# A change to a kernel

A Trainium2 kernel in Tile. Each change is traced through the code before it is run; then its result is given, and at the end why.

## The inputs

From the reference program:

~~~python
kernel_name = 'mk_conv_attn_hybrid_d2_conv_nhwc96_2d6478'
~~~

The reference program's inputs, by name, type and shape:

~~~text
x: float32 [32, 56, 56, 96]
L0_conv_Wr: float32 [96, 4]
L0_conv_br: float32 [4]
L0_conv_Wpw: float32 [4, 96, 384]
L0_conv_bpw: float32 [4, 384]
L0_conv_Wdw: float32 [4, 3, 3, 384]
L0_conv_bdw: float32 [4, 384]
L0_conv_Wpwl: float32 [4, 384, 96]
L0_conv_bpwl: float32 [4, 96]
L0_conv_g1: float32 [384]
L0_conv_b1: float32 [384]
L0_conv_m1: float32 [384]
L0_conv_v1: float32 [384]
L0_conv_g2: float32 [384]
L0_conv_b2: float32 [384]
L0_conv_m2: float32 [384]
L0_conv_v2: float32 [384]
L0_conv_g3: float32 [96]
L0_conv_b3: float32 [96]
L0_conv_m3: float32 [96]
L0_conv_v3: float32 [96]
L1_attn_w1: float32 [192, 96]
L1_attn_bn1_gamma: float32 [192]
L1_attn_bn1_beta: float32 [192]
L1_attn_bn1_mean: float32 [192]
L1_attn_bn1_var: float32 [192]
L1_attn_r: float32 [192, 192]
L1_attn_i: float32 [192, 192]
L1_attn_rb: float32 [192]
L1_attn_ib: float32 [192]
L1_attn_w2: float32 [96, 192]
L1_attn_bn2_gamma: float32 [96]
L1_attn_bn2_beta: float32 [96]
L1_attn_bn2_mean: float32 [96]
L1_attn_bn2_var: float32 [96]
L1_ffn_W1: float32 [384, 96]
L1_ffn_b1: float32 [384]
L1_ffn_W2: float32 [96, 384]
L1_ffn_b2: float32 [96]
~~~

## The kernel

This version passes the check below. Parts that the changes do not touch are left out, as marked.

~~~python
from contextlib import ExitStack
import numpy as np
import concourse.bass as bass
import concourse.tile as tile
from concourse import mybir
from concourse._compat import with_exitstack
from concourse.masks import make_identity
F32 = mybir.dt.float32
F16 = mybir.dt.float16
E5M2 = mybir.dt.float8e5
AF = mybir.ActivationFunctionType
ALU = mybir.AluOpType
AX = mybir.AxisListType
NE = 4
C = 96
M = 384
NC3 = M // 128
S = 56
N = S * S
CH = 192
K1 = S // 2 + 1
NQ = S // 2
PA = 4 * K1
KR = 2 * K1
PB = 2 * S
NS = 4
SW = S // NS
SQ = SW // 2
T = SW * S
TH = T // 2
BW = 8
TB = BW * S
G = 4
WAVES = (
# ... lines 35 to 37 left out
ON_VECTOR = (((2, 0, 4),), ((2, 4, 3), (1, 4, 2)))
TURN = {at: q for p in WAVES for wave in p for q, at in enumerate(wave)}
NPE = 2
GK = 8
GROUPS = [(0, 16), (16, 13)]
NKIND = 3
NSTK = 9 * NC3 + 2 * NC3 + 1
NMIX = NSTK + NPE * (G - 1)
EPS_CONV = 1e-3
EPS_ATTN = 1e-5
EPS_LN = 1e-5
ROWS = {}
# ... lines 50 to 56 left out
NROWS = _at
VECS = {}
# ... lines 59 to 66 left out
NVECS = _at
PE, DVE, ACT, POOL, SP = "PE", "DVE", "ACT", "POOL", "SP"
class Stream:
    def __init__(self, name, priority, gen, ready):
        self.name, self.priority, self.gen, self.ready = name, priority, gen, ready
        self.engine, self.after, self.takes = None, (), {}
    def wants(self, asked):
        if isinstance(asked, str):
            asked = (asked,)
        self.engine = asked[0]
        self.after = list(asked[1]) if len(asked) > 1 else []
        takes = asked[2] if len(asked) > 2 else ()
        if isinstance(takes, int):
            takes = ("ps",) * takes
        elif isinstance(takes, str):
            takes = (takes,)
        self.takes = {tag: takes.count(tag) for tag in takes}
class Plan:
    TAIL = {PE: 0.2, DVE: 0.12, ACT: 0.14, POOL: 0.1, SP: 0.0}
    def __init__(self, **buffers):
        self.free = dict.fromkeys((PE, DVE, ACT, POOL, SP), 0.0)
        self.now = self.ready = 0.0
        self.events = {}
        self.streams = []
        self.buffers = {tag: [0.0] * n for tag, n in buffers.items()}
        self.busy = dict.fromkeys(self.free, 0.0)
        self.port = {DVE: (0.0, 0.0), POOL: (0.0, 0.0)}
        self.gap = (0.0, 0.0)
    def tick(self, engine, us, port=False):
        start = max(self.free[engine], self.ready)
        if port:
            lo, hi = self.port[POOL if engine == DVE else DVE]
            if lo <= start < hi:
                start = hi
            self.port[engine] = (start, start + us)
        self.free[engine] = start + us
        self.now = max(self.now, start + us + self.TAIL[engine])
        self.busy[engine] += us
    def done(self, *key, late=0.0):
        self.events[key] = self.now + late
    def release(self, tag="ps", at=None):
        self.buffers[tag].append(self.now if at is None else at)
        self.buffers[tag].sort()
    def release_after(self, n, used):
        used.append(self.now)
        if len(used) == n:
            self.release(at=max(used))
    def idle(self):
        (lo, hi), self.gap = self.gap, (0.0, 0.0)
        return hi - lo
    def spawn(self, name, priority, gen):
        stream = Stream(name, priority, gen, self.now)
        self.streams.append(stream)
        self._advance(stream)
    def _advance(self, stream):
        engine = stream.engine
        try:
            stream.wants(next(stream.gen))
        except StopIteration:
            self.streams.remove(stream)
        same = engine == stream.engine and engine != DVE
        stream.ready = self.free[engine] if same else self.now
    def run(self):
        while self.streams:
            best = None
            for stream in self.streams:
                if any(len(self.buffers[tag]) < n for tag, n in stream.takes.items()):
                    continue
                ready = stream.ready
                missing = False
                for key in stream.after:
                    at = self.events.get(key)
                    if at is None:
                        missing = True
                        break
                    ready = max(ready, at)
                if missing:
                    continue
                for tag, n in stream.takes.items():
                    ready = max(ready, self.buffers[tag][n - 1])
                key = (max(ready, self.free[stream.engine]), stream.priority, ready)
                if best is None or key < best[0]:
                    best = key, ready, stream
            if best is None:
                raise RuntimeError(
                    "no stream can go on: "
                    + "; ".join(
                        f"{s.name} {[k for k in s.after if k not in self.events]} {s.takes}"
                        for s in self.streams
                    )
                )
            _, ready, stream = best
            has = self.free[PE]
            for tag, n in stream.takes.items():
                has = max(has, self.buffers[tag][n - 1])
                del self.buffers[tag][:n]
            self.gap = (has, ready) if stream.engine == PE else (0.0, 0.0)
            self.now = self.ready = ready
            self._advance(stream)
def _size(ap):
    return int(np.prod(ap.shape[1:]))
class Engine:
    def __init__(self, plan, engine, namespace, port=False):
        self.plan, self.engine, self.namespace, self.port = plan, engine, namespace, port
        self.loaded = []
    @property
    def behind(self):
        self.plan.ready = max(self.plan.ready, self.plan.now)
        return self
# ... lines 176 to 223 left out
):
    nc = tc.nc
    NB = x.shape[0]
    plan = None
    cp = ctx.enter_context(tc.tile_pool(name="const", bufs=1))
    psp = ctx.enter_context(tc.tile_pool(name="ps", bufs=4, space=bass.MemoryType.PSUM))
    dram = ctx.enter_context(tc.tile_pool(name="dram", bufs=2, space=bass.MemoryType.DRAM))
    def const(shape, dt, name):
        return cp.tile(shape, dt, tag=name, name=name)
    def psum(name):
        ps = psp.tile([128, 1024], F32, tag="ps", name=name)
        if plan is not None:
            for _ in range(min(40, int((plan.idle() - 0.3) / 0.19))):
                nc.tensor.matmul(ps[:PB, 0:PB], dftb_s, dftb_s, start=True, stop=True)
        return ps
    xpad = [const([C, (S + 2) * S], F32, f"x_{i}") for i in range(min(3, NB))]
    xs = [xpad[b % 3][:, S : S + N] for b in range(NB)]
    for b in range(min(3, NB)):
        nc.gpsimd.memset(xpad[b][:, 0:S], 0.0)
        nc.gpsimd.memset(xpad[b][:, S + N :], 0.0)
    wr_s = const([C, NE], F32, "wr_s")
    nc.sync.dma_start(wr_s, wr)
    nc.sync.dma_start(xs[0], x[0])
    prep = tc.tile_pool(name="prep", bufs=1)
    pp = prep.__enter__()
    row_s = pp.tile([128, NROWS], F32, tag="row_s", name="row_s")
    nc.sync.dma_start(row_s, rows.partition_broadcast(128))
    wpw_s = const([C, NE, M], F32, "wpw_s")
    nc.sync.dma_start(wpw_s, wpw)
    vec_s = const([128, NVECS], F32, "vec_s")
    nc.sync.dma_start(vec_s, vecs)
    stk_s = const([128, NMIX, NE + 1], F32, "stk_s")
    nc.sync.dma_start(stk_s[:, 0:NSTK, 0:NE], stk)
    wpwl_s = const([128, NE, NC3, C], F32, "wpwl_s")
    nc.sync.dma_start(wpwl_s, wpwl)
    w1c = const([C, CH], F32, "w1c")
    nc.sync.dma_start(w1c, w1t)
    dfta_s = const([PB, NQ, PA], F32, "dfta_s")
    nc.sync.dma_start(dfta_s, dfta)
    dftb_s = const([PB, PB], F32, "dftb_s")
    nc.sync.dma_start(dftb_s, dftb)
    w2_s = const([128, NKIND, 2, C], F32, "w2_s")
    nc.gpsimd.memset(w2_s, 0.0)
    nl_s = const([128, 4, NKIND], F32, "nl_s")
    lo = VECS["rd"][0]
    in_vecs = vecs[:, lo : lo + 8].rearrange("p (n h) -> p n h", h=2)
    for kind in range(NKIND):
        at = 128 * kind
        while at < 128 * kind + 128:
            ch, p = at % CH, at - 128 * kind
            h, c = divmod(ch, C)
            n = min(C - c, 128 - p)
            nc.sync.dma_start(w2_s[p : p + n, kind, at // CH, :], w2t[c : c + n, h, :])
            nc.sync.dma_start(nl_s[p : p + n, :, kind], in_vecs[c : c + n, :, h])
            at += n
    dftc_s = const([PB, PB], F32, "dftc_s")
    nc.sync.dma_start(dftc_s, dftc)
    dftd_s = const([PA, NQ, PB], F32, "dftd_s")
    nc.sync.dma_start(dftd_s, dftd)
    ident = const([128, 128], F32, "ident")
    make_identity(nc, ident)
    ident32 = const([128, 32], F32, "ident32")
    nc.vector.tensor_add(ident32, ident[:, 0:32], ident[:, 32:64])
    nc.vector.tensor_add(ident32, ident32, ident[:, 64:96])
    nc.vector.tensor_add(ident32, ident32, ident[:, 96:128])
    ident8 = const([PB, PB], E5M2, "ident8")
    nc.vector.tensor_copy(ident8, ident[:PB, :PB], saturate=False)
    ones = const([C, 128], F32, "ones")
    nc.gpsimd.memset(ones, 1.0)
    eps_ln = const([128, 1], F32, "eps_ln")
    nc.gpsimd.memset(eps_ln, EPS_LN)
    def vec(name):
        lo, hi = VECS[name]
        return vec_s[:, lo:hi]
    def turned(q):
        return (slice(32 * q, 128), slice(0, 128 - 32 * q)), (slice(0, 32 * q), slice(128 - 32 * q, 128))
# ... lines 300 to 304 left out
    nshift = const([128, CH], F32, "nshift")
# ... lines 306 to 312 left out
    def row(name, p=128):
        lo, hi = ROWS[name]
        return row_s[:p, lo:hi]
    def bn_scale(to, gamma, var, eps):
        nc.vector.tensor_scalar_add(to, var, eps)
        nc.scalar.activation(to, to, AF.Sqrt)
        nc.vector.reciprocal(to, to)
        nc.vector.tensor_mul(to, to, gamma)
# ... lines 321 to 324 left out
    s1row = pp.tile([C, M], F32, tag="s1row", name="s1row")
    bn_scale(s1row, row("g1", C), row("v1", C), EPS_CONV)
    s3row = pp.tile([128, C], F32, tag="s3row", name="s3row")
    bn_scale(s3row, row("g3"), row("v3"), EPS_CONV)
    sarow = pp.tile([128, CH], F32, tag="sarow", name="sarow")
    bn_scale(sarow, row("ag"), row("av"), EPS_ATTN)
    scrow = pp.tile([128, C], F32, tag="scrow", name="scrow")
# ... lines 332 to 336 left out
    for kind in range(NKIND):
        for j in range(2):
            nc.vector.tensor_mul(w2_s[:, kind, j, :], w2_s[:, kind, j, :], scrow)
    mean_m = pp.tile([C, C], F32, tag="mean_m", name="mean_m")
    nc.gpsimd.memset(mean_m, 1.0 / C)
    center_m = pp.tile([C, C], F32, tag="center_m", name="center_m")
# ... lines 343 to 350 left out
    for h, (at, n) in enumerate(((0, 128), (128, CH - 128))):
# ... lines 352 to 370 left out
    def bn_shift(to, beta, mean, scale, tag):
        tmp = pp.tile(list(mean.shape), F32, tag=tag, name=tag)
        nc.vector.tensor_mul(tmp, mean, scale)
        nc.vector.tensor_sub(to, beta, tmp)
# ... lines 375 to 381 left out
    for q in range(1, G):
        for to, at in turned(q):
            nc.sync.dma_start(
                stk_s[to, NSTK + NPE * (q - 1) : NSTK + NPE * q, :],
                stk_s[at, 10 * NC3 : 10 * NC3 + NPE, :],
            )
    f1 = pp.tile([C, M], F32, tag="f1", name="f1")
    nc.sync.dma_start(f1, fw1t)
    nc.vector.tensor_copy(fw1, f1, saturate=False)
    f2 = pp.tile([128, NC3, C], F32, tag="f2", name="f2")
    nc.sync.dma_start(f2, fw2t)
    nc.vector.tensor_copy(fw2, f2, saturate=False)
    q1 = pp.tile([128, NC3], E5M2, tag="q1", name="q1")
    nc.vector.tensor_copy(q1, vec("fb1"), saturate=False)
    nc.vector.tensor_copy(fb1, q1)
    q2 = pp.tile([128, 1], E5M2, tag="q2", name="q2")
    nc.vector.tensor_copy(q2, vec("fb2"), saturate=False)
    nc.vector.tensor_copy(fb2, q2)
    prep.__exit__(None, None, None)
    mixp = ctx.enter_context(tc.tile_pool(name="mix", bufs=2))
    sp = ctx.enter_context(tc.tile_pool(name="strip", bufs=1))
    diag = [[const([128, 9, 32], F32, f"diag_{i}_{c}") for c in range(NPE)] for i in range(2)]
    hp = [const([128, G * BW + 2, S + 2], F32, f"hp_{c}") for c in range(NC3)]
    for t in hp:
        nc.gpsimd.memset(t, 0.0)
    g2 = const([PB, max(nk + nk % 2 for _, nk in GROUPS), CH], F32, "g2")
    nc.gpsimd.memset(g2, 0.0)
    h2 = [const([128, G * TB], F32, f"h2_{c}") for c in range(NC3)]
    def slots(ps, p, n, width, used):
        return ps[:p, 0 : n * width].rearrange("p (n w) -> p n w", w=width)[:, :, 0:used]
    def halves(ps, p, n=TH):
        return slots(ps, p, 2, 512, n)
    def as_halves(ap):
        return ap.rearrange("p (j t) -> p j t", j=2)
    plan = Plan(ps=4, mir=2, zo=1, h16=4)
    V, W, A, P, Q = (
        Engine(plan, DVE, nc.vector), Engine(plan, DVE, nc.vector, True), Engine(plan, ACT, nc.scalar),
        Engine(plan, POOL, nc.gpsimd), Engine(plan, SP, nc.sync),
    )
    def mm(to, lhsT, rhs, start=True, stop=True, share=1):
        n, m = _size(to), _size(lhsT)
        if rhs.dtype == F32:
            us = 2 * max(0.00084 * n + 0.004, 0.00088 * m)
        else:
            us = 0.00042 * n + 0.004
        plan.tick(PE, us / share)
        nc.tensor.matmul(to, lhsT, rhs, start=start, stop=stop)
    def transpose(to, ap, eye):
        plan.tick(PE, 0.083)
        nc.tensor.transpose(to, ap, eye)
    def arrives(nbytes, *key):
        plan.done(*key, late=1.4 + nbytes / 220e3)
    mixed, small_of, wk2s, gds, yds, zs = {}, {}, {}, {}, {}, {}
    def loads():
        for b in range(NB):
            yield SP, [("out", b - 3, s) for s in range(NS) if b >= 3]
            if b:
                Q.dma_start(xs[b], x[b])
            arrives(4 * C * N if b else 0, "x", b)
    def mixing():
        for b in range(NB):
            yield DVE, [("x", b)] + [("x1", b - 2, s) for s in range(NS) if b >= 2]
            pooled = mixp.tile([C, 1], F32, tag="pooled", name=f"pooled_{b}")
            V.tensor_reduce(pooled, xs[b], AX.X, ALU.add)
            pool_b = mixp.tile([C, 128], F32, tag="pool_b", name=f"pool_b_{b}")
            V.behind.tensor_scalar(pool_b, ones, pooled, 1.0 / N, ALU.mult, ALU.mult)
            rw = mixp.tile([128, NE + 1], F32, tag="rw", name=f"rw_{b}")
            yield POOL
            P.memset(rw[:, NE : NE + 1], 1.0)
            yield PE, (), 1
            ps = psum(f"ps_rw_{b}")
            mm(ps[:, 0:NE], pool_b, wr_s)
            yield DVE
            V.tensor_add(rw[:, 0:NE], ps[:, 0:NE], br_s)
            plan.release()
            yield ACT
            A.activation(rw[:, 0:NE], rw[:, 0:NE], AF.Sigmoid)
            yield DVE
            wk = mixp.tile([C, M], F32, tag="wk", name=f"wk_{b}")
            V.tensor_scalar_mul(wk, wpw_s[:, 0, :], rw[:C, 0:1])
            for e in range(1, NE):
                W.behind.scalar_tensor_tensor(wk, wpw_s[:, e, :], rw[:C, e : e + 1], wk, ALU.mult, ALU.add)
            yield DVE
            by = rw.rearrange("p (k e) -> p k e", k=1)
            prod = mixp.tile([128, NMIX, NE + 1], F32, tag="prod", name=f"prod_{b}", bufs=1)
            W.tensor_mul(prod, stk_s, by.to_broadcast([128, NMIX, NE + 1]))
            small = mixp.tile([128, NMIX], F32, tag="small", name=f"small_{b}")
            V.behind.tensor_reduce(small, prod, AX.X, ALU.add)
            mixed[b] = wk
            small_of[b] = small
            plan.done("wk", b)
            for c in range(NPE):
                plan.spawn("diagonals", 3, diagonals(b, c))
            yield DVE
            wk2 = mixp.tile([128, NC3, C], F32, tag="wk2", name=f"wk2_{b}")
            V.tensor_scalar_mul(wk2, wpwl_s[:, 0], rw[:, 0:1])
            for e in range(1, NE):
                W.behind.scalar_tensor_tensor(wk2, wpwl_s[:, e], rw[:, e : e + 1], wk2, ALU.mult, ALU.add)
            yield SP
            wk2s[b] = [wk2]
            for q in range(1, G):
                wk2q = mixp.tile([128, NPE, C], F32, tag=f"wk2_{q}", name=f"wk2_{b}_{q}")
                for to, at in turned(q):
                    Q.dma_start(wk2q[to], wk2[at, 0:NPE])
                wk2s[b].append(wk2q)
            arrives(4 * 3 * 128 * NPE * C, "wk2", b)
    def diagonals(b, c):
        yield POOL, [("dwt", b - 2, 1, 0)] * (b >= 2)
        taps = small_of[b][:, 9 * c : 9 * c + 9].rearrange("p (t k) -> p t k", k=1)
        P.tensor_mul(
            diag[b % 2][c],
            ident32.rearrange("p (k j) -> p k j", k=1).to_broadcast([128, 9, 32]),
            taps.to_broadcast([128, 9, 32]),
        )
        plan.done("diag", b, c)
    def parts_of_all():
        for b in range(NB):
            for p in range(2):
                yield b, p, ((b, 0) if p else (b - 1, 1)) if (b, p) != (0, 0) else None
    def readers(b, p, c):
        on_pe = [("dwt", b, p, i) for i, w in enumerate(WAVES[p]) if c in [at[0] for at in w]]
        return on_pe + [("dwv", b, p, c)] * (c in [at[0] for at in ON_VECTOR[p]])
    def expansion():
        for b, p, before in parts_of_all():
            xb = xpad[b % 3]
            for c in (2, 0, 1):
                for part, (at, ns) in enumerate((((0, (9, 9)), (18, (8, 8))), ((0, (8, 8)), (16, (9,))))[p]):
                    yield PE, [("wk", b)] + (readers(*before, c) if before else []), 1
                    wk = mixed[b]
                    ps = psum(f"ps_pw_{b}_{p}_{c}_{part}")
                    for j, n in enumerate(ns):
                        lo = (G * BW * p + at + j * n) * S
                        mm(
                            ps[:, 512 * j : 512 * j + n * S],
                            wk[:, 128 * c : 128 * c + 128],
                            xb[:, lo : lo + n * S],
                        )
                    plan.spawn("evac pw", 5, expanded(b, p, c, part, at, ns, ps))
            plan.done("exp", b, p)
    def expanded(b, p, c, part, at, ns, ps):
        yield ACT
        k, n = len(ns), ns[0]
        A.activation(
            hp[c][:, at : at + k * n, 1 : S + 1].rearrange("p (j w) h -> p j w h", j=k),
            slots(ps, 128, k, 512, n * S).rearrange("p j (w h) -> p j w h", h=S),
            AF.Relu,
            bias=small_of[b][:, 9 * NC3 + c : 9 * NC3 + c + 1],
        )
        plan.release()
        if part == p:
            yield POOL
            P.memset(hp[c][:, 25 * p, :], 0.0)
        plan.done("hp", b, p, c, part)
    def convolved_tensor():
        for b, p, before in parts_of_all():
            for i, wave in enumerate(WAVES[p]):
                needs = [("prj", *before)] if before else []
                for c in {c for c, _ in wave}:
                    needs += [("hp", b, p, c, 0), ("hp", b, p, c, 1), ("diag", b, c)]
                yield PE, needs, 2
                ps = [psum(f"ps_dw_{b}_{p}_{i}_{u}") for u in range(2)]
                for t in range(9):
                    w, h = divmod(t, 3)
                    for q, (c, k) in enumerate(wave):
                        for g in range(G):
                            at = slice(32 * g, 32 * g + 32)
                            to = 32 * ((g + q) % G)
                            bank = 512 * (q % 2)
                            lo = BW * (k % G) + w
                            mm(
                                ps[q // 2][to : to + 32, bank : bank + TB],
                                diag[b % 2][c][at, t, :],
                                hp[c][at, lo : lo + BW, h : h + S],
                                start=(t == 0),
                                stop=(t == 8),
                                share=12.7,
                            )
                plan.tick(PE, 0.4)
                plan.done("dwt", b, p, i)
                plan.spawn("evac dw", 0, convolved(b, p, i, wave, ps))
    def convolved(b, p, i, wave, ps):
        for q, (c, k) in enumerate(wave):
            yield ACT
            at = NSTK + NPE * (q - 1) + c if q else 10 * NC3 + c
            A.activation(
                h2[c][:, TB * (k % G) : TB * (k % G) + TB],
                ps[q // 2][:, 512 * (q % 2) : 512 * (q % 2) + TB],
                AF.Relu,
                bias=small_of[b][:, at : at + 1],
            )
            if q % 2:
                plan.release()
        plan.done("h2t", b, p, i)
    def convolved_vector():
        for b, p, before in parts_of_all():
            for c, k0, nk in ON_VECTOR[p]:
                at = k0 % G
                to = h2[c][:, TB * at : TB * (at + nk)]
                to3 = to.rearrange("p (w h) -> p w h", h=S)
                needs = [("hp", b, p, c, 0), ("hp", b, p, c, 1)]
                if before:
                    needs.append(("prj", *before))
                for t in range(9):
                    yield (ACT if t == 0 else DVE), needs
                    small = small_of[b]
                    w, h = divmod(t, 3)
                    seen = hp[c][:, BW * at + w : BW * (at + nk) + w, h : h + S]
                    weight = small[:, 9 * c + t : 9 * c + t + 1]
                    if t == 0:
                        A.activation(to3, seen, AF.Copy, scale=weight)
                    else:
                        W.scalar_tensor_tensor(to3, seen, weight, to3, ALU.mult, ALU.add)
                plan.done("dwv", b, p, c)
                yield ACT
                k = 10 * NC3 + c
                A.activation(to, to, AF.Relu, bias=small[:, k : k + 1])
                plan.done("h2v", b, p, c)
    def projection():
        for b, p, _ in parts_of_all():
            needs = [("h2t", b, p, i) for i in range(len(WAVES[p]))] + [("wk2", b)]
            needs += [("h2v", b, p, c) for c, *_ in ON_VECTOR[p]]
            for s, blocks in (((0, (0, 1)), (1, (2, 3))), ((2, (4, 5)), (3, (6,))))[p]:
                yield PE, needs + [("exp", b, 1)] * (s == 1), 1
                ps = psum(f"ps_pwl_{b}_{s}")
                for c in range(NC3):
                    for j, k in enumerate(blocks):
                        at = TB * (k % G)
                        mm(
                            ps[:C, 512 * j : 512 * j + TB],
                            wk2s[b][TURN.get((c, k), 0)][:, c, :],
                            h2[c][:, at : at + TB],
                            start=(c == 0),
                            stop=(c == NC3 - 1),
                        )
                plan.spawn("evac prj", 3, projected(b, s, blocks, ps))
            plan.done("prj", b, p)
    def projected(b, s, blocks, ps):
        yield DVE
        n = len(blocks)
        strip = xs[b][:, blocks[0] * TB : (blocks[-1] + 1) * TB].rearrange("p (j t) -> p j t", j=n)
        V.scalar_tensor_tensor(
            strip, slots(ps, C, n, 512, TB), small_of[b][:C, NSTK - 1 : NSTK], strip,
            ALU.add, ALU.add,
        )
        plan.release()
        plan.done("x1", b, s)
    def moments(name, xt, s, who, out, kept=None):
        ps = psum(f"ps_t_{name}")
        for q in range(SQ):
            at = s * T + PB * q
            transpose(ps[:PB, 128 * q : 128 * q + C], xt[:, at : at + PB], ident[:C, :C])
        seen = slots(ps, PB, SQ, 128, C)
        if kept is not None:
            yield ACT
            A.copy(kept, seen)
            plan.release()
            seen = kept
        yield DVE
        st = sp.tile([PB, SQ, 6], F32, tag=f"st_{who}", name=f"st_{name}")
        for q in range(SQ):
            V.bn_stats(st[:, q, :], seen[:, q, :])
        if kept is None:
            plan.release()
        dm = sp.tile([PB, 2, SQ], F32, tag=f"dm_{who}", name=f"dm_{name}")
        d, v = dm[:, 0, :], dm[:, 1, :]
        W.behind.tensor_sub(d, st[:, :, 1], st[:, :, 4])
        W.tensor_add(v, st[:, :, 2], st[:, :, 5])
        W.behind.scalar_tensor_tensor(d, d, C / 4.0, d, ALU.mult, ALU.mult)
        W.behind.tensor_add(v, v, d)
        yield ACT
        rstd = sp.tile([PB, SQ], F32, tag=f"rstd_{who}", name=f"rstd_{name}")
        A.activation(rstd, v, AF.Sqrt, bias=eps_ln[:PB], scale=1.0 / C)
        yield DVE
        V.reciprocal(rstd, rstd)
        out[:] = st, rstd
    def forward(parity):
        for b in range(NB):
            for s in range(parity, NS, 2):
                yield PE, [("x1", b, s)] + [("g2 read", b - 2)] * (b >= 2), 1
                if b not in gds:
                    gds[b] = dram.tile([PA, NQ, CH], F32, tag="gd", name=f"gd_{b}")
                xt, gd, got = xs[b], gds[b], []
                yield from moments(f"a_{b}_{s}", xt, s, f"a{parity}", got)
                rstd = got[1]
                for q0, nq in ((0, 4), (4, 3)):
                    yield PE, (), 1
                    ps = psum(f"ps_w1_{b}_{s}_{q0}")
                    for q in range(nq):
                        at = s * T + PB * (q0 + q)
                        mm(ps[:PB, 256 * q : 256 * q + CH], xt[:, at : at + PB], w1c)
                    yield DVE
                    ha = sp.tile([PB, 4, CH], F32, tag=f"ha{parity}", name=f"ha_{b}_{s}_{q0}")
                    for q in range(nq):
                        V.scalar_tensor_tensor(
                            ha[:, q, :],
                            ps[:PB, 256 * q : 256 * q + CH],
                            rstd[:, q0 + q : q0 + q + 1],
                            nshift[:PB],
                            ALU.mult,
                            ALU.max,
                        )
                    plan.release()
                    yield PE, (), 1
                    ps = psum(f"ps_a_{b}_{s}_{q0}")
                    for q in range(nq):
                        mm(ps[:PA, 256 * q : 256 * q + CH], dfta_s[:, s * SQ + q0 + q, :], ha[:, q, :])
                    yield ACT
                    g = sp.tile([PA, 4, CH], F32, tag=f"g{parity}", name=f"g_{b}_{s}_{q0}")
                    A.copy(g[:, 0:nq, :], slots(ps, PA, nq, 256, CH))
                    plan.release()
                    yield SP
                    at = s * SQ + q0
                    Q.dma_start(gd[0:PB, at : at + nq, :], g[0:PB, 0:nq, :])
                    Q.dma_start(gd[PB:PA, at : at + nq, :], g[PB:PA, 0:nq, :])
                arrives(4 * PA * 4 * CH, "g", b, s)
    def frequency_loads():
        n = 0
        for b in range(NB):
            for i, (k0, nk) in enumerate(GROUPS):
                yield SP, [("g", b, s) for s in range(NS)] + [("g2", n - 1)] * (n >= 1)
                Q.dma_start(
                    g2[:, 0:nk, :],
                    gds[b][4 * k0 : 4 * (k0 + nk)].rearrange("(k a) q m -> (a q) k m", a=4),
                )
                arrives(4 * PB * nk * CH, "g2 here", n)
                n += 1
            plan.done("g2 read", b)
    def frequencies():
        n = 0
        flat = g2.rearrange("p k m -> p (k m)")
        for b in range(NB):
            for i, (k0, nk) in enumerate(GROUPS):
                for kind in range(NKIND):
                    yield PE, [("g2 here", n)] + [("z read", n - 1)] * (n >= 1), 1
                    ps = psum(f"ps_b_{b}_{k0}_{kind}")
                    size = (nk + (kind < 2)) // 2
                    for j in range(size):
                        at = 2 * CH * j + 128 * kind
                        mm(ps[:, 128 * j : 128 * j + PB], flat[:, at : at + 128], dftb_s)
                    plan.spawn("nonlinearity", 3, nonlinearity(n, b, k0, size, kind, ps))
                plan.done("g2", n)
                plan.spawn("spectrum", 4, spectrum(n, b, i, k0, nk))
                n += 1
    def nonlinearity(n, b, k0, nk, kind, ps):
        rd, idg, rb, ib = (nl_s[:, j, kind : kind + 1] for j in range(4))
        nr = nrd[:, kind : kind + 1]
        re = slots(ps, 128, nk, 128, S)
        im = ps[:, 0 : nk * 128].rearrange("p (n w) -> p n w", w=128)[:, :, S:PB]
        yield ACT
        zt = sp.tile([128, GK, PB], F32, tag=f"z_{kind}", name=f"z_{b}_{k0}_{kind}")
        zs[n, kind] = zt
        zr, zi = zt[:, 0:nk, 0:S], zt[:, 0:nk, S:PB]
        A.activation(zi, re, AF.Identity, scale=idg, bias=ib)
        first = k0 == 0 and kind < 2
        if first:
            A.activation(zr, re, AF.Identity, scale=rd, bias=rb)
            yield DVE
            n0 = CH - 128 if kind else 128
            at0 = zt[:n0, 0, 0 : S + 1 : S]
            V.tensor_add(at0, at0, dc[:n0, kind, :])
        yield ACT, (), "mir"
        used = []
        m = sp.tile([128, GK, PB], F32, tag="mir", name=f"mir_{b}_{k0}_{kind}", bufs=2)
        mr, mi = m[:, 0:nk, 0:S], m[:, 0:nk, S:PB]
        plan.spawn("imaginary parts", 1, imaginary_parts(n, kind, im, zi, mi, rd, nr, used))
        if not first:
            A.activation(zr, re, AF.Identity, scale=rd, bias=rb)
        A.activation(mr, im, AF.Abs, scale=idg)
        plan.release_after(2, used)
        yield POOL
        P.tensor_add(mr, mr, zr)
        yield ACT, [("im", n, kind)]
        A.activation(m[:, 0:nk, :], m[:, 0:nk, :], AF.Relu)
        yield DVE
        W.scalar_tensor_tensor(zr, zr, 2.0, mr, ALU.mult, ALU.max)
        W.scalar_tensor_tensor(zi, zi, 0.0, mi, ALU.max, ALU.subtract)
        plan.release("mir")
        plan.done("z", n, kind)
    def imaginary_parts(n, kind, im, zi, mi, rd, nr, used):
        yield DVE
        V.scalar_tensor_tensor(mi, im, nr, zi, ALU.mult, ALU.add)
        V.behind.scalar_tensor_tensor(zi, im, rd, zi, ALU.mult, ALU.add)
        plan.release_after(2, used)
        plan.done("im", n, kind)
    def spectrum(n, b, i, k0, nk):
        for at in range(0, nk, GK):
            some = min(GK, nk - at)
            needs = [("z", n, kind) for kind in range(NKIND)] + [("y", n - 1)] * (n >= 1)
            yield PE, needs + [("yt read", b - 2, s) for s in range(NS) if b >= 2], 1
            if b not in yds:
                yds[b] = dram.tile([PA, NQ, C], F32, tag="yd", name=f"yd_{b}")
            ps = psum(f"ps_w2_{b}_{k0}_{at}")
            for k in range(0, some, 2):
                w, j = min(2, some - k), (at + k) // 2
                to = slots(ps, PB, GK, 128, C)[:, k : k + w, :]
                used = 128 if w == 2 else CH - 128
                mm(to, zs[n, 1][:used, j, :], w2_s[:used, 1, 0:w, :], stop=False)
                for u in range(w):
                    mm(to[:, u, :], zs[n, 2 * u][:, j, :], w2_s[:, 2 * u, u, :], start=False, stop=u == w - 1)
            if at + some == nk:
                plan.done("z read", n)
            yield ACT, (), "zo"
            zo = sp.tile([PB, GK, C], F32, tag="zo", name=f"zo_{b}_{k0}_{at}")
            A.copy(zo[:, 0:some, :], slots(ps, PB, some, 128, C))
            plan.release()
            yield PE, (), 1
            ps = psum(f"ps_c_{b}_{k0}_{at}")
            for a in range(0, some, 4):
                e = min(a + 4, some)
                mm(
                    ps[:PB, 128 * a : 128 * e].rearrange("p (n w) -> p n w", w=128)[:, :, 0:C],
                    dftc_s,
                    zo[:, a:e, :],
                )
            yield DVE
            V.tensor_copy(zo[:, 0:some, :], slots(ps, PB, some, 128, C))
            plan.release()
            if at + some == nk:
                plan.done("y", n)
            yield SP
            k = k0 + at
            Q.dma_start(
                yds[b][4 * k : 4 * (k + some)].rearrange("(k a) q m -> (a q) k m", a=4), zo[:, 0:some, :]
            )
            plan.release("zo", plan.now + 2.6)
        arrives(4 * PB * GK * C, "yd", b, i)
    def inverse(parity):
        for b in range(NB):
            for s in range(parity, NS, 2):
                yield SP, [("yd", b, i) for i in range(len(GROUPS))]
                yt = sp.tile([PA, SQ, C], F32, tag=f"yt{parity}", name=f"yt_{b}_{s}")
# ... lines 813 to 824 left out
                V.scalar_tensor_tensor(
                    strip3, slots(ps, C, SQ, 128, PB), cb[:C], strip3, ALU.add, ALU.add
                )
                plan.release()
                yield PE, (), 1
                got = []
                nt = yt[0:PB]
                yield from moments(f"f_{b}_{s}", xs[b], s, f"f{parity}", got, nt)
                st, rstd = got
                nm = sp.tile([PB, SQ], F32, tag=f"nm{parity}", name=f"nm_{b}_{s}")
                W.tensor_add(nm, st[:, :, 1], st[:, :, 4])
                W.behind.scalar_tensor_tensor(nm, nm, -0.5, rstd, ALU.mult, ALU.mult)
                yield ACT
                nt8 = sp.tile([PB, SQ, C], E5M2, tag=f"nt8{parity}", name=f"nt8_{b}_{s}")
                for q in range(SQ):
                    A.activation(
                        nt8[:, q, :], nt[:, q, :], AF.Identity, scale=rstd[:, q : q + 1],
# ... lines 842 to 848 left out
                n = sp.tile([C, T], E5M2, tag=f"n8{parity}", name=f"n8_{b}_{s}")
# ... lines 850 to 855 left out
                for c in range(NC3):
                    yield PE, (), 1
                    ps = psum(f"ps_f1_{b}_{s}_{c}")
                    for j in range(2):
                        mm(
                            ps[:, 512 * j : 512 * j + TH],
                            fw1[:, 128 * c : 128 * c + 128],
                            n[:, j * TH : j * TH + TH],
                        )
                    plan.spawn("hidden", 0, hidden(parity, b, s, c, ps, h8))
                yield PE, [("h8", b, s, c) for c in range(NC3)], 1
                ps = psum(f"ps_f2_{b}_{s}")
                for c in range(NC3):
                    for j in range(2):
                        mm(
                            ps[:C, 512 * j : 512 * j + TH],
                            fw2[:, c, :],
# ... lines 873 to 877 left out
                y16 = sp.tile([128, T], F16, tag="h16", name=f"y16_{b}_{s}", bufs=4)[:C]
# ... lines 879 to 888 left out
    def hidden(parity, b, s, c, ps, h8):
        yield ACT, (), "h16"
        h16 = sp.tile([128, T], F16, tag="h16", name=f"h16_{b}_{s}_{c}", bufs=4)
        A.copy(as_halves(h16), halves(ps, 128))
        plan.release()
        yield DVE
        V.tensor_scalar(h16, h16, fb1[:, c : c + 1], 0.0, ALU.add, ALU.max)
        yield POOL
        h = sp.tile([128, T], E5M2, tag=f"h8{parity}_{c}", name=f"h8_{b}_{s}_{c}")
        P.tensor_copy(h, h16, saturate=False)
        plan.release("h16")
        h8[c] = h
        plan.done("h8", b, s, c)
    with tc.manual_schedule():
        for name, priority, stream in (
            ("loads", 0, loads()), ("mixing", 5, mixing()), ("inverse", 3, inverse(0)),
            ("inverse", 0, inverse(1)), ("frequency loads", 4, frequency_loads()),
            ("frequencies", 3, frequencies()), ("forward", 2, forward(0)),
            ("forward", 1, forward(1)), ("projection", 7, projection()),
            ("vector", 8, convolved_vector()), ("tensor", 6, convolved_tensor()),
            ("expansion", 9, expansion()),
        ):
            plan.spawn(name, priority, stream)
        plan.run()
def _dft_constants():
# ... lines 914 to 943 left out
def _lay_out(i):
    def chunks(v):
        v = np.asarray(v)
        return np.moveaxis(v.reshape((NC3, 128) + v.shape[1:]), 0, 1)
    def padded(v):
        o = np.zeros((128, 1), np.float32)
        o[:C, 0] = v
        return o
    def two(v):
        o = np.zeros((128, 2), np.float32)
        o[:C] = np.asarray(v).reshape(2, C).T
        return o
    i = {k: np.asarray(v) for k, v in i.items()}
    L, A, F = "L0_conv_", "L1_attn_", "L1_ffn_"
# ... lines 958 to 993 left out
def kernel(**inputs):
# ... lines 995 to 999 left out
    args = [
        nc.dram_tensor(k, v.shape, mybir.dt.from_np(v.dtype), kind="ExternalInput").ap()
        for k, v in arrays.items()
    ]
    args.append(nc.dram_tensor("out_0_dram", (nb, C, N), F32, kind="ExternalOutput").ap())
# ... lines 1005 to 1007 left out
    got = r.results[0]["out_0_dram"]
    return np.ascontiguousarray(got.reshape(nb, C, S, S).transpose(0, 3, 2, 1))
~~~

## The check

Each version is built for the chip and then run in the instruction-level simulator with its race detector on. The run must end, and the outputs must be finite and agree with the reference within bounds. A version can fail by a data race, a semaphore race, a deadlock, NaN or inf, wrong values, a read of memory that it has not written, or a refusal by the build. The simulator fills memory that was never written with NaN and refuses most reads of bytes that still belong to an earlier tile. Tile gives a tile its slot at its first write; tiles of one tag take their slots in the order in which the code first writes them, while other ready work may be reordered; a deadlock over slots is found when the kernel is built.

## Change 1, to the kernel above

~~~diff
--- before.py
+++ after.py
@@ -21,11 +21,13 @@
 K1 = S // 2 + 1
 NQ = S // 2
 PA = 4 * K1
+SP64 = 64
 KR = 2 * K1
 PB = 2 * S
 NS = 4
 SW = S // NS
 SQ = SW // 2
+FWD = [(0, 8), (8, 8), (16, 8), (24, 4)]
 T = SW * S
 TH = T // 2
 BW = 8
@@ -244,6 +246,7 @@
     wr_s = const([C, NE], F32, "wr_s")
     nc.sync.dma_start(wr_s, wr)
     nc.sync.dma_start(xs[0], x[0])
+    mixp = ctx.enter_context(tc.tile_pool(name="mix", bufs=2))
     prep = tc.tile_pool(name="prep", bufs=1)
     pp = prep.__enter__()
     row_s = pp.tile([128, NROWS], F32, tag="row_s", name="row_s")
@@ -258,10 +261,16 @@
     nc.sync.dma_start(wpwl_s, wpwl)
     w1c = const([C, CH], F32, "w1c")
     nc.sync.dma_start(w1c, w1t)
-    dfta_s = const([PB, NQ, PA], F32, "dfta_s")
-    nc.sync.dma_start(dfta_s, dfta)
     dftb_s = const([PB, PB], F32, "dftb_s")
-    nc.sync.dma_start(dftb_s, dftb)
+    for c in range(2):
+        for i in range(2):
+            for odd in range(2):
+                to, at = NQ * (2 * c + i) + odd, NQ * (2 * (c ^ odd) + i) + odd
+                nc.scalar.dma_start(dftb_s[to : to + NQ - odd : 2, :], dftb[at : at + NQ - odd : 2, :])
+    f1 = pp.tile([C, M], F32, tag="f1", name="f1")
+    nc.sync.dma_start(f1, fw1t)
+    f2 = pp.tile([128, NC3, C], F32, tag="f2", name="f2")
+    nc.sync.dma_start(f2, fw2t)
     w2_s = const([128, NKIND, 2, C], F32, "w2_s")
     nc.gpsimd.memset(w2_s, 0.0)
     nl_s = const([128, 4, NKIND], F32, "nl_s")
@@ -273,19 +282,20 @@
             ch, p = at % CH, at - 128 * kind
             h, c = divmod(ch, C)
             n = min(C - c, 128 - p)
-            nc.sync.dma_start(w2_s[p : p + n, kind, at // CH, :], w2t[c : c + n, h, :])
-            nc.sync.dma_start(nl_s[p : p + n, :, kind], in_vecs[c : c + n, :, h])
+            nc.scalar.dma_start(w2_s[p : p + n, kind, at // CH, :], w2t[c : c + n, h, :])
+            nc.scalar.dma_start(nl_s[p : p + n, :, kind], in_vecs[c : c + n, :, h])
             at += n
-    dftc_s = const([PB, PB], F32, "dftc_s")
-    nc.sync.dma_start(dftc_s, dftc)
-    dftd_s = const([PA, NQ, PB], F32, "dftd_s")
-    nc.sync.dma_start(dftd_s, dftd)
     ident = const([128, 128], F32, "ident")
     make_identity(nc, ident)
     ident32 = const([128, 32], F32, "ident32")
     nc.vector.tensor_add(ident32, ident[:, 0:32], ident[:, 32:64])
     nc.vector.tensor_add(ident32, ident32, ident[:, 64:96])
     nc.vector.tensor_add(ident32, ident32, ident[:, 96:128])
+    spread = const([PB, 2 * SP64], F32, "spread")
+    nc.gpsimd.memset(spread, 0.0)
+    for r in range(2):
+        at = SP64 * r + 8
+        nc.vector.tensor_copy(spread[:, at : at + S], ident[:PB, S * r : S * r + S])
     ident8 = const([PB, PB], E5M2, "ident8")
     nc.vector.tensor_copy(ident8, ident[:PB, :PB], saturate=False)
     ones = const([C, 128], F32, "ones")
@@ -385,11 +395,23 @@
                 stk_s[to, NSTK + NPE * (q - 1) : NSTK + NPE * q, :],
                 stk_s[at, 10 * NC3 : 10 * NC3 + NPE, :],
             )
-    f1 = pp.tile([C, M], F32, tag="f1", name="f1")
-    nc.sync.dma_start(f1, fw1t)
+    dfta_all = pp.tile([128, NQ, PA], F32, tag="dfta_all", name="dfta_all")
+    nc.gpsimd.memset(dfta_all, 0.0)
+    for r in range(2):
+        nc.sync.dma_start(dfta_all[SP64 * r + 8 : SP64 * r + SP64], dfta[S * r : S * r + S])
+    dfta_s = const([128, NQ, SP64], F32, "dfta_s")
+    nc.gpsimd.memset(dfta_s, 0.0)
+    for r in range(2):
+        at = slice(SP64 * r, SP64 * r + SP64)
+        nc.gpsimd.tensor_copy(
+            dfta_s[at, :, 0:KR].rearrange("p q (k i) -> p q k i", i=2),
+            dfta_all[at].rearrange("p q (k r i) -> p q k r i", r=2, i=2)[:, :, :, r, :],
+        )
+    dftc_s = const([PB, PB], F32, "dftc_s")
+    nc.sync.dma_start(dftc_s, dftc)
+    dftd_s = const([PA, NQ, PB], F32, "dftd_s")
+    nc.sync.dma_start(dftd_s, dftd)
     nc.vector.tensor_copy(fw1, f1, saturate=False)
-    f2 = pp.tile([128, NC3, C], F32, tag="f2", name="f2")
-    nc.sync.dma_start(f2, fw2t)
     nc.vector.tensor_copy(fw2, f2, saturate=False)
     q1 = pp.tile([128, NC3], E5M2, tag="q1", name="q1")
     nc.vector.tensor_copy(q1, vec("fb1"), saturate=False)
@@ -398,7 +420,6 @@
     nc.vector.tensor_copy(q2, vec("fb2"), saturate=False)
     nc.vector.tensor_copy(fb2, q2)
     prep.__exit__(None, None, None)
-    mixp = ctx.enter_context(tc.tile_pool(name="mix", bufs=2))
     sp = ctx.enter_context(tc.tile_pool(name="strip", bufs=1))
     diag = [[const([128, 9, 32], F32, f"diag_{i}_{c}") for c in range(NPE)] for i in range(2)]
     hp = [const([128, G * BW + 2, S + 2], F32, f"hp_{c}") for c in range(NC3)]
@@ -516,7 +537,7 @@
                             wk[:, 128 * c : 128 * c + 128],
                             xb[:, lo : lo + n * S],
                         )
-                    plan.spawn("evac pw", 5, expanded(b, p, c, part, at, ns, ps))
+                    plan.spawn("evac pw", 6, expanded(b, p, c, part, at, ns, ps))
             plan.done("exp", b, p)
     def expanded(b, p, c, part, at, ns, ps):
         yield ACT
@@ -558,7 +579,7 @@
                             )
                 plan.tick(PE, 0.4)
                 plan.done("dwt", b, p, i)
-                plan.spawn("evac dw", 0, convolved(b, p, i, wave, ps))
+                plan.spawn("evac dw", 3, convolved(b, p, i, wave, ps))
     def convolved(b, p, i, wave, ps):
         for q, (c, k) in enumerate(wave):
             yield ACT
@@ -613,7 +634,7 @@
                             start=(c == 0),
                             stop=(c == NC3 - 1),
                         )
-                plan.spawn("evac prj", 3, projected(b, s, blocks, ps))
+                plan.spawn("evac prj", 0, projected(b, s, blocks, ps))
             plan.done("prj", b, p)
     def projected(b, s, blocks, ps):
         yield DVE
@@ -625,32 +646,38 @@
         )
         plan.release()
         plan.done("x1", b, s)
-    def moments(name, xt, s, who, out, kept=None):
+    def moments(name, xt, lo, n, who, out, kept=None):
         ps = psum(f"ps_t_{name}")
-        for q in range(SQ):
-            at = s * T + PB * q
+        for q in range(n):
+            at = PB * (lo + q)
             transpose(ps[:PB, 128 * q : 128 * q + C], xt[:, at : at + PB], ident[:C, :C])
-        seen = slots(ps, PB, SQ, 128, C)
+        seen = slots(ps, PB, n, 128, C)
         if kept is not None:
             yield ACT
             A.copy(kept, seen)
             plan.release()
             seen = kept
         yield DVE
-        st = sp.tile([PB, SQ, 6], F32, tag=f"st_{who}", name=f"st_{name}")
-        for q in range(SQ):
+        st = sp.tile([PB, 8, 6], F32, tag=f"st_{who}", name=f"st_{name}")[:, 0:n]
+        for q in range(n):
             V.bn_stats(st[:, q, :], seen[:, q, :])
-        if kept is None:
-            plan.release()
-        dm = sp.tile([PB, 2, SQ], F32, tag=f"dm_{who}", name=f"dm_{name}")
+        dm = sp.tile([PB, 2, 8], F32, tag=f"dm_{who}", name=f"dm_{name}")[:, :, 0:n]
         d, v = dm[:, 0, :], dm[:, 1, :]
         W.behind.tensor_sub(d, st[:, :, 1], st[:, :, 4])
         W.tensor_add(v, st[:, :, 2], st[:, :, 5])
         W.behind.scalar_tensor_tensor(d, d, C / 4.0, d, ALU.mult, ALU.mult)
         W.behind.tensor_add(v, v, d)
+        np_ = PB
+        if kept is None:
+            yield PE
+            np_ = 2 * SP64
+            mm(ps[:, C : C + n], spread, v)
+            v = ps[:, C : C + n]
         yield ACT
-        rstd = sp.tile([PB, SQ], F32, tag=f"rstd_{who}", name=f"rstd_{name}")
-        A.activation(rstd, v, AF.Sqrt, bias=eps_ln[:PB], scale=1.0 / C)
+        rstd = sp.tile([np_, 8], F32, tag=f"rstd_{who}", name=f"rstd_{name}")[:, 0:n]
+        A.activation(rstd, v, AF.Sqrt, bias=eps_ln[:np_], scale=1.0 / C)
+        if kept is None:
+            plan.release()
         yield DVE
         V.reciprocal(rstd, rstd)
         out[:] = st, rstd
@@ -659,50 +686,73 @@
             for s in range(parity, NS, 2):
                 yield PE, [("x1", b, s)] + [("g2 read", b - 2)] * (b >= 2), 1
                 if b not in gds:
-                    gds[b] = dram.tile([PA, NQ, CH], F32, tag="gd", name=f"gd_{b}")
-                xt, gd, got = xs[b], gds[b], []
-                yield from moments(f"a_{b}_{s}", xt, s, f"a{parity}", got)
+                    gds[b] = dram.tile([2, KR, NQ, CH], F32, tag="gd", name=f"gd_{b}")
+                gd, got = gds[b], []
+                lo, n = FWD[s]
+                yield from moments(f"a_{b}_{s}", xs[b], lo, n, f"a{parity}", got)
                 rstd = got[1]
-                for q0, nq in ((0, 4), (4, 3)):
+                for q0 in range(0, n, 4):
                     yield PE, (), 1
                     ps = psum(f"ps_w1_{b}_{s}_{q0}")
-                    for q in range(nq):
-                        at = s * T + PB * (q0 + q)
-                        mm(ps[:PB, 256 * q : 256 * q + CH], xt[:, at : at + PB], w1c)
+                    for q in range(4):
+                        for r in range(2):
+                            at = S + PB * (lo + q0 + q) + S * r - 8
+                            mm(
+                                ps[SP64 * r : SP64 * r + SP64, 256 * q : 256 * q + CH],
+                                xpad[b % 3][:, at : at + SP64],
+                                w1c,
+                                share=2,
+                            )
                     yield DVE
-                    ha = sp.tile([PB, 4, CH], F32, tag=f"ha{parity}", name=f"ha_{b}_{s}_{q0}")
-                    for q in range(nq):
+                    ha = sp.tile([128, 4, CH], F32, tag=f"ha{parity}", name=f"ha_{b}_{s}_{q0}")
+                    for q in range(4):
                         V.scalar_tensor_tensor(
                             ha[:, q, :],
-                            ps[:PB, 256 * q : 256 * q + CH],
+                            ps[:, 256 * q : 256 * q + CH],
                             rstd[:, q0 + q : q0 + q + 1],
-                            nshift[:PB],
+                            nshift,
                             ALU.mult,
                             ALU.max,
                         )
                     plan.release()
                     yield PE, (), 1
                     ps = psum(f"ps_a_{b}_{s}_{q0}")
-                    for q in range(nq):
-                        mm(ps[:PA, 256 * q : 256 * q + CH], dfta_s[:, s * SQ + q0 + q, :], ha[:, q, :])
+                    for q in range(0, 4, 2):
+                        for odd in range(2):
+                            for r in range(2):
+                                c = r ^ odd
+                                at = slice(SP64 * r, SP64 * r + SP64)
+                                to = 512 * odd + 128 * q
+                                m = KR if c else SP64
+                                mm(
+                                    ps[SP64 * c : SP64 * c + m, to : to + CH],
+                                    dfta_s[at, lo + q0 + q + odd, 0:m],
+                                    ha[at, q + odd, :],
+                                    share=3.3,
+                                )
                     yield ACT
-                    g = sp.tile([PA, 4, CH], F32, tag=f"g{parity}", name=f"g_{b}_{s}_{q0}")
-                    A.copy(g[:, 0:nq, :], slots(ps, PA, nq, 256, CH))
+                    g = sp.tile([128, 4, CH], F32, tag=f"g{parity}", name=f"g_{b}_{s}_{q0}")
+                    np_ = SP64 + KR
+                    A.copy(
+                        g[:np_].rearrange("p (j o) m -> p o j m", o=2),
+                        ps[:np_].rearrange("p (o j w) -> p o j w", o=2, j=2)[:, :, :, 0:CH],
+                    )
                     plan.release()
                     yield SP
-                    at = s * SQ + q0
-                    Q.dma_start(gd[0:PB, at : at + nq, :], g[0:PB, 0:nq, :])
-                    Q.dma_start(gd[PB:PA, at : at + nq, :], g[PB:PA, 0:nq, :])
-                arrives(4 * PA * 4 * CH, "g", b, s)
+                    at = lo + q0
+                    for c in range(2):
+                        Q.dma_start(gd[c, :, at : at + 4, :], g[SP64 * c : SP64 * c + KR])
+                arrives(8 * KR * 4 * CH, "g", b, s)
     def frequency_loads():
         n = 0
         for b in range(NB):
             for i, (k0, nk) in enumerate(GROUPS):
                 yield SP, [("g", b, s) for s in range(NS)] + [("g2", n - 1)] * (n >= 1)
-                Q.dma_start(
-                    g2[:, 0:nk, :],
-                    gds[b][4 * k0 : 4 * (k0 + nk)].rearrange("(k a) q m -> (a q) k m", a=4),
-                )
+                for c in range(2):
+                    Q.dma_start(
+                        g2[S * c : S * c + S, 0:nk, :],
+                        gds[b][c, 2 * k0 : 2 * (k0 + nk)].rearrange("(k i) q m -> (i q) k m", i=2),
+                    )
                 arrives(4 * PB * nk * CH, "g2 here", n)
                 n += 1
             plan.done("g2 read", b)
@@ -718,9 +768,9 @@
                     for j in range(size):
                         at = 2 * CH * j + 128 * kind
                         mm(ps[:, 128 * j : 128 * j + PB], flat[:, at : at + 128], dftb_s)
-                    plan.spawn("nonlinearity", 3, nonlinearity(n, b, k0, size, kind, ps))
+                    plan.spawn("nonlinearity", 1, nonlinearity(n, b, k0, size, kind, ps))
                 plan.done("g2", n)
-                plan.spawn("spectrum", 4, spectrum(n, b, i, k0, nk))
+                plan.spawn("spectrum", 2, spectrum(n, b, i, k0, nk))
                 n += 1
     def nonlinearity(n, b, k0, nk, kind, ps):
         rd, idg, rb, ib = (nl_s[:, j, kind : kind + 1] for j in range(4))
@@ -829,7 +879,7 @@
                 yield PE, (), 1
                 got = []
                 nt = yt[0:PB]
-                yield from moments(f"f_{b}_{s}", xs[b], s, f"f{parity}", got, nt)
+                yield from moments(f"f_{b}_{s}", xs[b], q0, SQ, f"f{parity}", got, nt)
                 st, rstd = got
                 nm = sp.tile([PB, SQ], F32, tag=f"nm{parity}", name=f"nm_{b}_{s}")
                 W.tensor_add(nm, st[:, :, 1], st[:, :, 4])
@@ -862,7 +912,7 @@
                             fw1[:, 128 * c : 128 * c + 128],
                             n[:, j * TH : j * TH + TH],
                         )
-                    plan.spawn("hidden", 0, hidden(parity, b, s, c, ps, h8))
+                    plan.spawn("hidden", 3, hidden(parity, b, s, c, ps, h8))
                 yield PE, [("h8", b, s, c) for c in range(NC3)], 1
                 ps = psum(f"ps_f2_{b}_{s}")
                 for c in range(NC3):
@@ -901,12 +951,12 @@
         plan.done("h8", b, s, c)
     with tc.manual_schedule():
         for name, priority, stream in (
-            ("loads", 0, loads()), ("mixing", 5, mixing()), ("inverse", 3, inverse(0)),
-            ("inverse", 0, inverse(1)), ("frequency loads", 4, frequency_loads()),
-            ("frequencies", 3, frequencies()), ("forward", 2, forward(0)),
-            ("forward", 1, forward(1)), ("projection", 7, projection()),
-            ("vector", 8, convolved_vector()), ("tensor", 6, convolved_tensor()),
-            ("expansion", 9, expansion()),
+            ("loads", 0, loads()), ("mixing", 7, mixing()), ("inverse", 2, inverse(0)),
+            ("inverse", 2, inverse(1)), ("frequency loads", 5, frequency_loads()),
+            ("frequencies", 3, frequencies()), ("forward", 3, forward(0)),
+            ("forward", 3, forward(1)), ("projection", 5, projection()),
+            ("vector", 4, convolved_vector()), ("tensor", 5, convolved_tensor()),
+            ("expansion", 6, expansion()),
         ):
             plan.spawn(name, priority, stream)
         plan.run()
~~~

### Trace

1. Hunks in order.
- Constants: `SP64 = 64`, `FWD = [(0, 8), (8, 8), (16, 8), (24, 4)]`.
- `mixp` opens before `prep`.
- `dftb_s` is loaded by eight ACT-queue DMAs with partition step 2; `f1`, `f2` load earlier.
- `w2_s`, `nl_s` loads move to the ACT queue; `dftc_s`, `dftd_s` loads move later.
- New const `spread` [112, 128].
- New `dfta_all` [128, 28, 116] in `prep`; `dfta_s` becomes [128, 28, 64].
- Priorities of spawned streams change in several hunks.
- `moments` takes `lo, n`; tiles sized 8; a new matmul `spread` into `ps[:, 96:96+n]`.
- `forward`: strips from `FWD`, 64-wide windows of `xpad`, tiled matmuls, `gd` [2, 58, 28, 192].
- `frequency_loads`: two DMAs into `g2`.
- `inverse` passes `q0, SQ` to `moments`.
- Stream priorities.

2. Which tokens does `forward` read, and are they ready? It still waits on `("x1", b, s)` alone. `projection` has blocks (0,1), (2,3), (4,5), (6,) with TB = 448, so `x1` strips end at tokens 896, 1792, 2688, 3136. `FWD` times PB = 112 gives 0..896, 896..1792, 1792..2688, 2688..3136. The strips match exactly. The window is `at = S + PB*(lo+q0+q) + S*r - 8`, 64 wide. For s=1, q=0, r=0 it starts 8 tokens inside strip 0. For s=0 it starts at xpad column 48, in the memset pad. The last window is 56+3024+56-8 = 3128..3192, inside 3248. Those 8 extra tokens always hold finite data: loaded x, a residual or, for s=0, the zeros of the memset pad. Tile orders each read against any writer of `xpad` in program order.

3. Do the 8 extra rows reach the result? In `ps_w1`, partitions 64r..64r+7 hold the extra tokens and 64r+8..64r+63 hold the 56 real ones. `spread[:, 64r+8 : 64r+64] = ident[:112, 56r : 56r+56]`, so output partition 64r+8+j takes `v[56r+j]`. Padding partitions get 0, so rstd = 1/sqrt(1e-5), about 316, which is finite. `dfta_all` is memset to 0 and loaded only at 64r+8..64r+64, so those rows meet zero weights. Finite times zero adds nothing.

4. The `spread` matmul writes `ps[:, 96:96+n]`, n ≤ 8, columns 96..103 of bank 0. Transposes use 128q..128q+96, so the columns are free. `bn_stats` has already read the bank, and a first_mm clears bits, not data. `lhsT` is [112, 128] and `v` is an SBUF [112, n] slice, both fp32. ACT reads PSUM with `bias=eps_ln[:128]`, a tile of 128 partitions. `plan.release()` now follows that read, once per call, so the count of four slots stays balanced. The new `yield PE` takes no slot. Eight transposes end at column 992 ≤ 1024.

5. Column tiles in `ps_w1`: outputs start at partitions 0 and 64, contraction 96 rows from partition 0, same row tile. The Trainium skill, "PSUM — Partial Sum Buffer", states that different column tiles may share a bank on disjoint partitions. Columns 256q..256q+192 stay inside one bank. All 128 partitions are written before `scalar_tensor_tensor` reads them; `nshift` and `rstd` both have 128 partitions from 0.

6. Row tiles in `ps_a`, the sharp case. With `c = r ^ odd` and `to = 512*odd + 128*q`:
- odd=0, r=0: bank 0, partitions 0..63.
- odd=0, r=1: bank 0, partitions 64..121.
- odd=1, r=0: bank 1, partitions 64..121.
- odd=1, r=1: bank 1, partitions 0..63.
q=2 repeats this at columns 256 and 768. Each bank × quadrant is therefore written by one row tile only. Bank 0 still takes writes from row tile 0 and row tile 64 back to back. The same skill page measures the collision per bank × quadrant, but also quotes the vendor rule that different row tiles cannot share a bank at once. In `convolved_tensor`, one q sends four row tiles g into one bank at partitions `32*((g+q)%G)`, the same pattern at finer grain. By the measured rule `c = r ^ odd` keeps the writes apart; the stricter wording leaves a small doubt.

7. Is every byte that `A.copy` reads written? It reads `ps[:122]` as (o j w) with w = 256, columns 0..192 of each: 0, 256, 512, 768. For c=0, `m = SP64` writes 64 partitions, 58..63 from zero columns of the memset `dfta_s`. For c=1, `m = KR` writes 64..121. All covered. `g` index is (j o) = 2j+o = q+odd, matching `ha[at, q+odd]`. The DMA reads `g[64c : 64c+58]`, at most partition 121. n = 8, 8, 8, 4 divides by 4, so `gd` rows q 0..27 are all written.

8. Index meaning. The old output index is (k a) with a = (r i), taken from `"(k r i)"` with 29·2·2 = 116. The new path keeps, for input rows of half r, only output columns of the same r. This is exact only if `dfta` is zero across halves; `_dft_constants` is left out. `gd[c]` holds half r = c ^ (q odd). `g2` partition is 56c + 28i + q. The old partition was 28(2r+i) + q.

9. The `dftb_s` permutation must follow. `to = 28(2c+i)+odd`, `at = 28(2(c^odd)+i)+odd`, step 2. For odd=0 rows to..to+26, 14 rows. For odd=1 the slice ends at to+27, offsets 1, 3, .., 27, again 14 rows. Eight DMAs × 14 = 112 partitions, each once. The largest stop is 85+27 = 112, in range. Row q at half c takes old row c ^ odd, agreeing with step 8.

10. Is a partition step of 2 legal on the SBUF side? The Trainium skill, "SBUF — State Buffer", demands a one-row step in dim 0 for compute engines. For DMA queues the rule concerns non-leading dims that step partitions. Here the step is in dim 0, and on a step of two rows there the Trainium skill does not say. DMA starts at partitions 8, 72 and 56 are not engine operands. This stays an open risk of refusal.

11. GpSimd copy: both sides start at partition 0 or 64, in SBUF, with three free dims (q, k, i). 58 = 29·2 fits. Tile orders it after the memsets and DMAs.

12. Space. `dfta_s` shrinks from 28·116·4 = 12992 to 7168 bytes; `spread` adds 512. `prep` grows by 12992 and now coexists with `mix`, whose printed tiles are about 19 KiB. `strip` opens only after `prep` closes and shows over 40 KiB in printed tiles. Const tiles created after `prep` belong to the earlier pool, so `prep` stands where `strip` later stands. Printed `prep` tiles plus `row_s` cannot be totalled, since NROWS is left out.

13. `q0` in `inverse`: lines 813 to 824 are left out, so its definition is not visible. The call needs `q0 = s*SQ`. With `kept` set, `np_ = PB` and the path equals the old one on sliced tiles.

14. Priorities change the order `Plan` emits and, through `plan.idle()`, how many filler matmuls `psum` issues. Slot takes and releases stay counted for `ps`, `mir`, `zo`, `h16`. Single-slot tags `ha`, `g`, `st_`, `rstd_` are per parity and used in sequence within one stream. `gd` reuse keeps `("g2 read", b - 2)`.

15. No printed line shows a certain fault. Possible ones, by first meeting: refusal of the stepped-partition DMA or lack of space, then a bank conflict in `ps_a`, then values resting on unseen constants. The riskiest new access is the pair of row tiles in `ps_a`, closed by `c = r ^ odd` with `to = 512 * odd + 128 * q`. The forecast is a pass.

Verdict before the run: it passes the check (chance of passing: 66 in 100).

### Result

The version passed the check.

## Why change 1 passed

A near version read memory that it had not written, or went out of bounds:

~~~text
RuntimeError: Attempt to read data for psum tensor ps_a_0_0_0_1032 (id: 28) accessed memory that's potentially conflicting with
  - ps_dw_0_1_0_0_831 (line 236, id: 24)
~~~

From that version to this one:

~~~diff
--- before.py
+++ after.py
@@ -400,9 +400,10 @@
     for r in range(2):
         nc.sync.dma_start(dfta_all[SP64 * r + 8 : SP64 * r + SP64], dfta[S * r : S * r + S])
-    dfta_s = const([128, NQ, KR], F32, "dfta_s")
+    dfta_s = const([128, NQ, SP64], F32, "dfta_s")
+    nc.gpsimd.memset(dfta_s, 0.0)
     for r in range(2):
         at = slice(SP64 * r, SP64 * r + SP64)
         nc.gpsimd.tensor_copy(
-            dfta_s[at].rearrange("p q (k i) -> p q k i", i=2),
+            dfta_s[at, :, 0:KR].rearrange("p q (k i) -> p q k i", i=2),
             dfta_all[at].rearrange("p q (k r i) -> p q k r i", r=2, i=2)[:, :, :, r, :],
         )
@@ -723,7 +724,8 @@
                                 at = slice(SP64 * r, SP64 * r + SP64)
                                 to = 512 * odd + 128 * q
+                                m = KR if c else SP64
                                 mm(
-                                    ps[SP64 * c : SP64 * c + KR, to : to + CH],
-                                    dfta_s[at, lo + q0 + q + odd, :],
+                                    ps[SP64 * c : SP64 * c + m, to : to + CH],
+                                    dfta_s[at, lo + q0 + q + odd, 0:m],
                                     ha[at, q + odd, :],
                                     share=3.3,
~~~

The weak place is the evacuation of `ps_a`. One `A.copy` reads `ps[:np_]` with `np_ = SP64 + KR` = 122 partitions, at columns 0, 256, 512 and 768, 192 wide. The useful rows are 0..57 and 64..121, so 58..63 are read only because they lie between.

The near version wrote `ps[SP64 * c : SP64 * c + KR, to : to + CH]`, which for c=0 stops at partition 57. The message names `ps_a_0_0_0_1032` as read while conflicting with `ps_dw_0_1_0_0_831`, the slot's earlier tile. It names no instruction, but that `A.copy` is the only printed instruction that reads a `ps_a` tile, and it stands in both versions.

Here `m = KR if c else SP64` makes each c=0 matmul write 64 partitions. Its six extra weight columns exist and are zero because `dfta_s` is `[128, NQ, SP64]` and memset first.

The deciding rule is the check's, and the message reports its breach: the simulator refuses most reads of bytes that still belong to an earlier tile. The Trainium skill, "PSUM — Partial Sum Buffer", is looser: bytes a matmul leaves unwritten keep old data and stay readable. The stores take only `g[SP64 * c : SP64 * c + KR]`, so the stale rows would likely never reach `gd` on a chip (not run).

The trace in hindsight. The forecast was right. Step 7 decided it, counting partitions 58..63 as written through `m = SP64`; step 15 ranked the row tiles as riskiest instead.

Step 12 is false in "about 19 KiB": the printed `mix` tiles total 12176 bytes per partition before padding, about 12 KiB. Step 2's "alone" is too strong: for `b >= 2` the same `yield` also waits on `("g2 read", b - 2)`, as step 14 notes, though this does not touch the tokens.

The pass settles, for the build and simulator, the stepped-partition DMA of step 10, the space of step 12, the values of steps 8 and 9, and `q0` in step 13. Steps 8 and 13 rested on left-out lines; step 12 guessed at pool placement. Step 6's doubt, two row tiles in one bank on different quadrants, raised nothing in the simulator and stays open for the chip (not run).

To carry over. When matmul outputs are packed at partition offsets such as 0 and 64 with fewer rows than the spacing, and one copy evacuates the whole span, check that the current PSUM tile writes the gap partitions in every column range that the copy reads.
